# A change to a kernel

A Trainium2 kernel in raw Bass. Each change is traced through the code before it is run; then its result is given, and at the end why.

## The inputs

The reference program's inputs, by name, type and shape:

~~~text
x: float32 [2048, 64]
adj: int32 [2048, 2048]
L0_gnn_Qw: float32 [64, 512]
L0_gnn_Qb: float32 [512]
L0_gnn_Kw: float32 [64, 512]
L0_gnn_Kb: float32 [512]
L0_gnn_Vw: float32 [64, 512]
L0_gnn_Vb: float32 [512]
L0_gnn_a: float32 [8, 1024, 8]
L0_gnn_Pw: float32 [512, 64]
L0_gnn_Pb: float32 [64]
L1_gnn_w_k: float32 [64, 8]
L1_gnn_w_q: float32 [64, 8]
L2_gnn_W: float32 [64, 64]
L2_gnn_a: float32 [128, 1]
~~~

## The kernel

This version passes the check below. Parts that the changes do not touch are left out, as marked.

~~~python
import math
from contextlib import ExitStack
import concourse.bass as bass
from concourse import mybir
P = 128
ALU = mybir.AluOpType
ACT = mybir.ActivationFunctionType
AX = mybir.AxisListType
F32 = mybir.dt.float32
BF16 = mybir.dt.bfloat16
U8 = mybir.dt.uint8
I32 = mybir.dt.int32
LN_EPS = 1e-5
NORM_EPS = 1e-12
BALL_EPS = 1e-7
SLOPE = 0.2
MASKED = -9e15
def gnn_stack(nc, x_d, adj_d, Qw, Qb, Kw, Kb, Vw, Vb, a_rel, Pw, Pb, w_k, w_q, W2, a2, out_d):
    N, D = x_d.shape
    NT = N // P
    H = a_rel.shape[2]
    DM = Qw.shape[1]
    DC = DM // P
    REL = 2
    E = w_k.shape[1]
    HALF = 512
    TW = 2 * HALF
    NB = N // TW
    PARTS = 3
    DA = D + 1
    DX = D + 2
    RING = 16
    BLOCKS = N // HALF
    PER_HEAD = BLOCKS * NT
    PAIR = 2 * PER_HEAD
    SLOTS = 4
    NQ = 2 * REL * H
    ctx = ExitStack()
    with ctx:
        def sb(name, shape, dt=F32):
            return ctx.enter_context(nc.sbuf_tensor(name, shape, dt))
        big = sb("big", [P, NT * N])
        mask = sb("mask", [P, NT, N], U8)
# ... lines 44 to 46 left out
        work = sb("work", [P, NT, D])
# ... lines 48 to 50 left out
        stat = sb("stat", [P, 8, NT])
        small = sb("small", [P, 64])
# ... lines 53 to 63 left out
        def part(n, shape=None):
            v = big[:, at[0]:at[0] + n]
            at[0] += n
            return v
# ... lines 68 to 78 left out
        split = part(NQ * PARTS * NT // 2).bitcast(BF16).rearrange("p (q c t) -> p q c t", q=NQ, c=PARTS)
# ... lines 80 to 88 left out
        NADJ = RING * HALF * 2 // N
        eT = big[:, :].rearrange("p (t n) -> p t n", t=NT)
        Q_PART, K_PART = (0, 1, 0, 2, 0, 1), (0, 0, 1, 0, 2, 1)
        ER = len(Q_PART) * E
# ... lines 93 to 95 left out
        KQ = NT * 2 * E
# ... lines 97 to 101 left out
        Y = [y[:, :, :], h[:, :, 0:D], y[:, :, :], h[:, :, 0:D]]
        APPS = len(Y)
        TB = HALF // P
        at[0] = 0
        lhs3 = part(N)
        rden = part(N)
        rdis = part(N)
        NW = 8
        wA = part(NW * HALF).rearrange("p (r n) -> p r n", r=NW)
        wB = part(NW * HALF).rearrange("p (r n) -> p r n", r=NW)
        wC = part(NW * HALF).rearrange("p (r n) -> p r n", r=NW)
        wD = part(NW * HALF).rearrange("p (r n) -> p r n", r=NW)
        assert at[0] <= NT * N
        at[0] = 3 * N
        g3 = part(2 * NT * DX).rearrange("p (v t d) -> p v t d", v=2, t=NT)
        at[0] = 3 * N
        z = part(NT * DX).rearrange("p (t d) -> p t d", t=NT)
        w3 = part(NT * D).rearrange("p (t d) -> p t d", t=NT)
        ps = ctx.enter_context(nc.psum_tensor("ps", [P, 8, HALF], F32))
        psb = ps[:, :, :].rearrange("p b n -> p (b n)").bitcast(BF16).rearrange("p (b n) -> p b n", b=8)
        split_d = nc.dram_tensor("split_scratch", [NQ, PARTS, N], BF16, kind="Internal").ap()
        split2_d = nc.dram_tensor("split2_scratch", [4, PARTS, N], BF16, kind="Internal").ap()
        m_d = nc.dram_tensor("max_scratch", [H, N], F32, kind="Internal").ap()
        m2_d = nc.dram_tensor("max2_scratch", [1, N], F32, kind="Internal").ap()
        vp_d = nc.dram_tensor("value_scratch", [H, P, NT * DA], F32, kind="Internal").ap()
        names = """x_in w_in a_in l12_in rows_in staged0 staged1 valued0 valued1 rows_out split_out m_out vp_out
            out_done ids ids2 ones dve_chain act_chain pool_chain
            adj_turned adj_copied adj_copied_b ln_var ln_std h_ready h_turned hT_ready
            w_turned w_copied wa_done wall_ready s_done s_read mx_done mx_read mxrow mxb m_ready split_ready
            split_turned split_copied m_turned m_copied vw_done vw_ready vp_done vp_read vp_ones
            scores scores_seen selected relus leaked shifted weights products acc_free
            out_turned out_taken half_sums quarter_sums head_sums x_ready norm_sq norm_rt kq_done kq_ready kqn_done kqn_read big_ready
            kq_t big_b big_s big_bias e_scores e_exp e_masked e_products y_read y_turned y_ready y_products
            ops2 wh_done wh_ready s2_done x2 den dis den_c dis_c logs ratio ratioc un l1 l2 art scl scl_e wgt wgt_pool wm3 turned3 mirrored sums
            z_read z_turned z_ready v_sq v_rt th_in th sec_done g_ready g_turned g_read""".split()
        s = {n: ctx.enter_context(nc.semaphore(n)) for n in names}
        adj_in = [ctx.enter_context(nc.semaphore(f"adj_in{n}")) for n in range(NADJ)]
        staged = [s["staged0"], s["staged1"]]
        valued = [s["valued0"], s["valued1"]]
        STAGED = 16 * (4 * 2 + 1)
        def bc(v, n=D):
            return v.unsqueeze(2).to_broadcast([P, NT, n])
        def row_group(op, b, g, r0, n):
            return op[32 * g + r0:32 * g + r0 + n, b, :]
        block = ctx.enter_context(nc.Block())
        @block.sync
        def _(sp):
            def stage(b, sq, s2q, m_row):
                sp.dma_start(mrow[:, b, :], m_row.to_broadcast([P, N])).then_inc(staged[b], 16)
                for g in range(4):
                    sp.dma_start(row_group(op_l, b, g, 0, PARTS), s2q(g // 2)).then_inc(staged[b], 16)
                    sp.dma_start(row_group(op_r, b, g, PARTS, PARTS), sq(g // 2)).then_inc(staged[b], 16)
            def stage_values(b, v_src):
                sp.dma_start(vst[:, b, :, :].rearrange("p t d -> p (t d)"), v_src).then_inc(valued[b], 16)
# ... lines 156 to 178 left out
            def stage_head(b, head):
                stage(b, lambda r: split_d[bass.ds(head + r * H, 1), :, :].rearrange("o c n -> (o c) n"),
                      lambda r: split_d[bass.ds(head + (REL + r) * H, 1), :, :].rearrange("o c n -> (o c) n"),
                      m_d[bass.ds(head, 1), :])
            def values(head):
                return vp[:, head, :, :].rearrange("p t d -> p (t d)")
# ... lines 185 to 205 left out
            sp.wait_ge(s["m_out"], 32)
            sp.dma_start(mrow[:, 0, :], m2_d[0:1, :].to_broadcast([P, N])).then_inc(s["ops2"], 16)
            sp.wait_ge(s["rows_out"], 16 * (NQ * PARTS * NT // P + 2))
            sp.wait_ge(s["ones"], 5)
            for g in range(4):
                sp.dma_start(row_group(op_l, 0, g, 0, PARTS), split2_d[2 + g // 2, :, :]).then_inc(s["ops2"], 16)
                sp.dma_start(row_group(op_r, 0, g, PARTS, PARTS), split2_d[g // 2, :, :]).then_inc(s["ops2"], 16)
            sp.wait_ge(s["x_ready"], 4)
            sp.dma_start(out_d.rearrange("(t p) d -> p t d", p=P), x[:, :, :]).then_inc(s["out_done"], 16)
            sp.wait_ge(s["out_done"], 16)
        TILES0 = H * PER_HEAD
        ADJ_FIRST = 3
        PROLOGUE = ([("adj", t) for t in range(ADJ_FIRST)] + [("hT", 0)]
                    + [("value", 0), ("value", 1), ("adj", 3), ("value", 2), ("value", 3), ("adj", 4), ("value", 4),
                       ("adj", 5), ("max", 0), ("value", 5), ("max", 1), ("value", 6), ("max", 2), ("value", 7)]
                    + [x for t in range(6, NT) for x in ([("value", t + 2)] if t + 2 < NT else []) + [("adj", t)]])
        TILES1 = [(2 * jp + w, b) for jp in range(NT // 2) for b in range(NB) for w in range(2)]
        n1 = len(TILES1)
        POOL_SUMS = [t for t in range(NT) if t % 4 != 3]
        TILES3 = [(jt, c) for jt in range(NT) for c in range(jt // (HALF // P), BLOCKS)[::-1 if jt else 1]]
        n3 = len(TILES3)
        MIRROR = [c > jt // (HALF // P) for jt, c in TILES3]
        MIRRORS = [sum(MIRROR[:k + 1]) for k in range(n3)]
        LAG_T, LAG_M, LAG_S = 5, 6, 7
        SHARE = 3
        on_pool = [m % SHARE == SHARE - 1 for m in range(n3)]
        POOLED = [sum(on_pool[:m + 1]) for m in range(n3)]
        LAG_E = 3
        LAG_W, LAG_P = 5, 7
        @block.gpsimd
        def _(pool):
            for t in range(NADJ):
                pool.dma_start(adjb[:, t, :], adj_d[t * P:(t + 1) * P, :]).then_inc(adj_in[t], 16)
            pool.memset(ident[:, :], 0.0).then_inc(s["ids"], 1)
            pool.memset(identb[:, :], 0.0).then_inc(s["ids"], 1)
            pool.wait_ge(s["ids"], 2)
            for m in (ident, identb):
                pool.affine_select(out=m[:, :], in_=m[:, :], compare_op=ALU.not_equal, fill=1.0, base=0,
                                   pattern=[[-1, P]], channel_multiplier=1).then_inc(s["ids2"], 1)
            pool.memset(op_l[:, :, :], 1.0).then_inc(s["ones"], 1)
            pool.memset(op_r[:, :, :], 1.0).then_inc(s["ones"], 1)
            pool.memset(onesf[:, :], 1.0).then_inc(s["ones"], 1)
            for t in range(NADJ, NT):
                pool.wait_ge(s["adj_turned"], 2 * (t - NADJ + 1))
                pool.dma_start(adjb[:, t % NADJ, :], adj_d[t * P:(t + 1) * P, :])\
                    .then_inc(adj_in[t % NADJ], 16)
            def shift(k, kk, b):
                i0 = kk // NT % BLOCKS * HALF
                pool.wait_ge(s["leaked"], k + 1)
                pool.tensor_tensor(ring[:, kk % RING, :], ring[:, kk % RING, :], mrow[:, b, i0:i0 + HALF],
                                   ALU.subtract).then_inc(s["shifted"], 1)
            with pool.Fori(0, H // 2) as i:
                for kk in range(PAIR):
                    shift(i * PAIR + kk, kk, kk // PER_HEAD)
            for t in POOL_SUMS:
                v = per_head[:, t, :, :]
                n = POOL_SUMS.index(t)
                pool.wait_ge(s["out_taken"], t + 1)
                pool.tensor_tensor(v[:, 0:4, :], v[:, 0:4, :], v[:, 4:8, :], ALU.add).then_inc(s["half_sums"], 1)
                pool.wait_ge(s["half_sums"], n + 1)
                pool.tensor_tensor(v[:, 0:2, :], v[:, 0:2, :], v[:, 2:4, :], ALU.add).then_inc(s["quarter_sums"], 1)
                pool.wait_ge(s["quarter_sums"], n + 1)
                pool.tensor_tensor(y[:, t, :], v[:, 0, :], v[:, 1, :], ALU.add).then_inc(s["head_sums"], 1)
            pool.wait_ge(s["big_bias"], 1)
            pool.wait_ge(s["e_products"], n1 // 2)
            pool.memset(op_l[:, :, :], 1.0).then_inc(s["ones"], 1)
            pool.memset(op_r[:, :, :], 1.0).then_inc(s["ones"], 1)
            for kk in range(PER_HEAD):
                shift(TILES0 + kk, kk, 0)
            for k in range(n3 + 3):
                m = k - 3
                if m >= 0 and on_pool[m]:
                    u = m % NW
                    pool.wait_ge(s["scl_e"], m + 1)
                    pool.wait_ge(s["art"], m + 1)
                    pool.tensor_tensor(wD[:, u, :], wD[:, u, :], wB[:, u, :], ALU.mult).then_inc(s["wgt_pool"], 1)
                if k < n3:
                    u = k % NW
                    pool.wait_ge(s["logs"], 2 * k + 2)
                    pool.tensor_tensor(wB[:, u, :], wB[:, u, :], wA[:, u, :], ALU.subtract).then_inc(s["ratio"], 1)
                if 1 <= k <= n3:
                    u = (k - 1) % NW
                    pool.wait_ge(s["l2"], k)
                    pool.tensor_tensor(wD[:, u, :], wD[:, u, :], wC[:, u, :], ALU.subtract).then_inc(s["art"], 1)
        @block.vector
        def _(dve):
            chain = [0]
            def link(ins):
                chain[0] += 1
                ins.then_inc(s["dve_chain"], 1)
                dve.wait_ge(s["dve_chain"], chain[0])
            def ts(out, in_, s1, s2, o0, o1=None):
                if o1 is None:
                    return dve.tensor_scalar(out, in_, s1, None, o0)
                return dve.tensor_scalar(out, in_, s1, s2, o0, o1)
            def tt(out, a, b, op):
                return dve.tensor_tensor(out, a, b, op)
            roots = [0]
            def root(dst, var):
                ts(stat[:, 4, :], var, 1.0, None, ALU.mult).then_inc(s["ln_var"], 1)
                roots[0] += 1
                dve.wait_ge(s["ln_std"], roots[0])
                link(dve.reciprocal(stat[:, 6, :], stat[:, 5, :]))
                link(tt(stat[:, 6, :], stat[:, 6, :], var, ALU.mult))
                link(tt(stat[:, 6, :], stat[:, 6, :], stat[:, 5, :], ALU.add))
                link(ts(stat[:, 6, :], stat[:, 6, :], 0.5, None, ALU.mult))
                link(dve.reciprocal(dst, stat[:, 6, :]))
            def center(v):
                link(dve.reduce_sum(stat[:, 0, :], v, AX.X))
                link(ts(stat[:, 0, :], stat[:, 0, :], 1.0 / D, None, ALU.mult))
                link(tt(work[:, :, :], v, bc(stat[:, 0, :]), ALU.subtract))
            def sum_squares(dst, v, scratch):
                link(tt(scratch, v, v, ALU.mult))
                link(dve.reduce_sum(dst, scratch, AX.X))
            def layer_norm(last=True):
                center(x[:, :, :])
                sum_squares(stat[:, 1, :], work[:, :, :], h[:, :, 0:D])
                link(ts(stat[:, 1, :], stat[:, 1, :], 1.0 / D, LN_EPS, ALU.mult, ALU.add))
                root(stat[:, 2, :], stat[:, 1, :])
                link(tt(work[:, :, :], work[:, :, :], bc(stat[:, 2, :]), ALU.mult))
                r = ts(h[:, :, 0:D], work[:, :, :], 0.0, None, ALU.max)
                if last:
                    r.then_inc(s["h_ready"], 1)
                else:
                    link(r)
            def split3(src, rem, dst):
                link(dve.tensor_copy(dst[:, :, 0, :], src))
                link(tt(rem, src, dst[:, :, 0, :], ALU.subtract))
                link(dve.tensor_copy(dst[:, :, 1, :], rem))
                link(tt(rem, rem, dst[:, :, 1, :], ALU.subtract))
                dve.tensor_copy(dst[:, :, 2, :], rem).then_inc(s["split_ready"], 1)
            def copy_h(n, rows):
                dve.wait_ge(s["h_turned"], n)
                dve.tensor_copy(hT[0:rows, 0:N // 2], ps[0:rows, 0:2, :].rearrange("p b n -> p (b n)"))\
                    .then_inc(s["hT_ready"], 1)
# ... lines 341 to 359 left out
            RH = REL * H
            dve.reduce_max(small[:, 0:RH], s_nat[:, RH:2 * RH, :], AX.X).then_inc(s["mx_done"], 1)
            dve.wait_ge(s["mx_read"], 1)
            link(dve.reduce_max(small[0:RH, 20:21], ps[0:RH, 7, 0:P], AX.X))
            ts(small[0:RH, 24:24 + RH], ident[0:RH, 0:RH], small[0:RH, 20:21], None, ALU.mult).then_inc(s["mxrow"], 1)
            dve.wait_ge(s["mxb"], 1)
            link(dve.tensor_copy(small[:, 40:40 + RH], ps[:, 7, P:P + RH]))
            link(tt(m_nat, s_nat[:, 0:RH, :], small[:, 40:40 + RH].unsqueeze(2).to_broadcast([P, RH, NT]), ALU.add))
            link(ts(m_tmp, m_nat, SLOPE, None, ALU.mult))
            link(tt(m_nat, m_nat, m_tmp, ALU.max))
            tt(m_tmp[:, 0:H, :], m_nat[:, 0:H, :], m_nat[:, H:RH, :], ALU.max).then_inc(s["m_ready"], 1)
            dve.wait_ge(s["split_turned"], 1)
            dve.tensor_copy(splitT[:, 0:2 * HALF], psb[:, 4, :])
# ... lines 373 to 375 left out
            HB = NT // 2
# ... lines 377 to 380 left out
            def select(k, kk):
                jt, i0 = kk % NT, kk // NT % BLOCKS * HALF
                dve.wait_ge(s["scores"], k + 1)
                dve.sem_inc(s["scores_seen"], 1)
                dve.copy_predicated(ps[:, kk % SLOTS, :], mask[:, jt, i0:i0 + HALF], ps[:, 4 + kk % 2, :])\
                    .then_inc(s["selected"], 1)
            def leak(k, kk):
                r = ring[:, kk % RING, :]
                dve.wait_ge(s["relus"], k + 1)
                dve.scalar_tensor_tensor(r, ps[:, kk % SLOTS, :], SLOPE, r, ALU.mult, ALU.add)\
                    .then_inc(s["leaked"], 1)
            def take_sums(k, kk, head):
                blk = kk // NT
                dve.wait_ge(s["products"], k + 1)
                dst = outT[0:DA, bass.ds(head, 1), :] if not isinstance(head, int) else outT[0:DA, head:head + 1, :]
                i0 = blk % BLOCKS * HALF
                dve.tensor_copy(dst.rearrange("p o n -> p (o n)")[:, i0:i0 + HALF], ps[0:DA, 6 + blk % 2, :])\
                    .then_inc(s["acc_free"], 1)
            def tiles(base, n, head0, carried, drain):
                for kk in range(n + (LAG_P + 2 if drain else 0)):
                    if kk < n:
                        select(base + kk, kk)
                    if (kk >= 1 or carried) and kk - 1 < n:
                        leak(base + kk - 1, kk - 1)
                    e = kk - LAG_P - 1
                    if e % NT == NT - 1 and (e >= 0 or carried) and e < n:
                        if e == NT - 1 and not carried and n == PAIR:
                            dve.wait_ge(s["vp_out"], 16 * (H - 2))
                            for b in range(2):
                                dve.wait_ge(valued[b], 16)
                        take_sums(base + e, e, head0 + e // PER_HEAD)
# ... lines 412 to 437 left out
            link(ts(stat[:, 2, :], stat[:, 2, :], 1.0 / NORM_EPS, None, ALU.min))
            tt(h[:, :, 0:D], work[:, :, :], bc(stat[:, 2, :]), ALU.mult).then_inc(s["h_ready"], 1)
            copy_h(2, DA)
            dve.wait_ge(s["kqn_done"], 1)
# ... lines 442 to 454 left out
            dve.reduce_max(small[:, 0:2], stat[:, 0:2, :].rearrange("p a t -> p (a t)").rearrange("p (t w) -> p w t", w=2),
                           AX.X).then_inc(s["mx_done"], 1)
            dve.wait_ge(s["kq_t"], 1)
            dve.tensor_copy(qT[0:ER, :].rearrange("p (b n) -> p b n", b=2), psb[0:ER, 0:2, :]).then_inc(s["kq_ready"], 1)
            dve.wait_ge(s["big_ready"], 1)
            link(dve.reduce_max(small[0:1, 2:4], ps[0:1, 5, 0:2 * P].rearrange("p (w n) -> p w n", w=2), AX.X))
            tt(small[0:1, 4:5], small[0:1, 2:3], small[0:1, 3:4], ALU.mult).then_inc(s["big_b"], 1)
            dve.wait_ge(s["big_s"], 1)
            ts(small[:, 6:7], ps[:, 5, 2 * P:2 * P + 1], -1.0, None, ALU.mult).then_inc(s["big_bias"], 1)
            for k in range(n1):
                jt, b = TILES1[k]
                e = eT[:, jt, b * TW:(b + 1) * TW]
                dve.wait_ge(s["e_exp"], k + 1)
                tt(e, e, mask[:, jt, b * TW:(b + 1) * TW], ALU.mult).then_inc(s["e_masked"], 1)
            def take_y(n, c):
                dve.wait_ge(s["y_turned"], n * BLOCKS + c + 1)
# ... lines 471 to 496 left out
            copy_h(3, DA)
            dve.wait_ge(s["s2_done"], 1)
            s2v = s_nat[:, 0:4, :]
            dve.memset(s2v[:, 0:1, :], 0.0)
# ... lines 501 to 503 left out
            split3(s2v, s_rem[:, 0:4, :], split[:, 0:4, :, :])
            dve.reduce_max(small[:, 0:1], s_nat[:, 3, :], AX.X).then_inc(s["mx_done"], 1)
            dve.wait_ge(s["mx_read"], 2)
            dve.reduce_max(small[0:1, 20:21], ps[0:1, 4, 0:P], AX.X).then_inc(s["mxrow"], 1)
            dve.wait_ge(s["mxb"], 2)
            link(dve.tensor_copy(small[:, 40:41], ps[:, 4, P:P + 1]))
            link(ts(m_nat[:, 0, :], s_nat[:, 1, :], small[:, 40:41], None, ALU.add))
            link(ts(m_tmp[:, 1, :], m_nat[:, 0, :], SLOPE, None, ALU.mult))
            tt(m_tmp[:, 0, :], m_nat[:, 0, :], m_tmp[:, 1, :], ALU.max).then_inc(s["m_ready"], 1)
            dve.wait_ge(s["split_turned"], 2)
            dve.tensor_copy(splitT[0:96, 0:2 * P], psb[0:96, 0, 0:2 * P]).then_inc(s["split_copied"], 1)
            dve.wait_ge(s["m_turned"], 2)
            dve.tensor_copy(mT[0:NT, :], ps[0:NT, 4, 0:P]).then_inc(s["m_copied"], 1)
            dve.memset(vst[:, 0, :, D:DA], 1.0)
            dve.wait_ge(s["wh_done"], 1)
            dve.tensor_copy(vst[:, 0, :, 0:D], ps[:, 6:8, :].rearrange("p b (t d) -> p (b t) d", d=D))\
                .then_inc(s["wh_ready"], 1)
            tiles(TILES0, PER_HEAD, 0, False, True)
            dve.wait_ge(s["out_turned"], NT + 1)
            v = ps[:, 0:4, :].rearrange("p b (t d) -> p (b t) d", d=P)
            link(dve.reciprocal(stat[:, 3, :], v[:, :, D]))
            link(tt(y[:, :, :], v[:, :, 0:D], bc(stat[:, 3, :]), ALU.mult))
            ts(work[:, :, :], y[:, :, :], 0.0, None, ALU.min).then_inc(s["x2"], 1)
            link(dve.scalar_tensor_tensor(x[:, :, :], y[:, :, :], 0.0, x[:, :, :], ALU.max, ALU.add))
            dve.wait_ge(s["x2"], 2)
            link(dve.scalar_tensor_tensor(x[:, :, :], work[:, :, :], 1.0, x[:, :, :], ALU.subtract, ALU.add))
            layer_norm(last=False)
            link(tt(work[:, :, :], h[:, :, 0:D], h[:, :, 0:D], ALU.mult))
            link(dve.reduce_sum(h[:, :, DA:DX].rearrange("p t o -> p (t o)"), work[:, :, :], AX.X))
            for v in range(2):
                ts(g3[:, v, :, 0:D], h[:, :, 0:D], -2.0, None, ALU.mult)
                dve.memset(g3[:, v, :, D + v:D + v + 1], 1.0)
                r = dve.tensor_copy(g3[:, v, :, D + 1 - v:D + 2 - v], h[:, :, DA:DX])
            r.then_inc(s["h_ready"], 1)
            dve.wait_ge(s["h_turned"], 4)
            dve.tensor_copy(lhs3[0:DX, :], ps[0:DX, 0:4, :].rearrange("p b n -> p (b n)")).then_inc(s["g_read"], 1)
            dve.wait_ge(s["g_turned"], 2)
            dve.tensor_copy(rdis[0:DX, :], ps[0:DX, 0:4, :].rearrange("p b n -> p (b n)")).then_inc(s["g_read"], 1)
            LO, HI = 2.0 * math.log(BALL_EPS), 2.0 * math.log(1.0 - 1e-5)
            def mask3(m):
                u, (jt, c) = m % NW, TILES3[m]
                tt(wC[:, u, :], wD[:, u, :], mask[:, jt, c * HALF:(c + 1) * HALF], ALU.mult).then_inc(s["wm3"], 1)
            for k in range(n3 + LAG_M):
                m = k - 4
                if 0 <= m < n3 and on_pool[m]:
                    dve.wait_ge(s["wgt_pool"], POOLED[m])
                    mask3(m)
                if k >= LAG_M and MIRROR[k - LAG_M]:
                    m = k - LAG_M
                    u, (jt, c) = m % NW, TILES3[m]
                    j0 = c * (HALF // P)
                    dve.wait_ge(s["turned3"], MIRRORS[m])
                    tt(wA[:, u, :].rearrange("p (j n) -> p j n", n=P),
                       ps[:, 2 + MIRRORS[m] % 2, :].rearrange("p (j n) -> p j n", n=P),
                       mask[:, j0:j0 + HALF // P, jt * P:(jt + 1) * P], ALU.mult).then_inc(s["mirrored"], 1)
                if k < n3:
                    u = k % NW
                    if k >= NW:
                        dve.wait_ge(s["sums"], k - NW + 1)
                    dve.wait_ge(s["den"], k + 1)
                    ts(wA[:, u, :], ps[:, 0, :], BALL_EPS, None, ALU.max).then_inc(s["den_c"], 1)
                    dve.wait_ge(s["dis"], k + 1)
                    ts(wB[:, u, :], ps[:, 1, :], BALL_EPS, None, ALU.max)\
                        .then_inc(s["dis_c"], 1)
                if 2 <= k < n3 + 2:
                    u = (k - 2) % NW
                    dve.wait_ge(s["un"], k - 1)
                    dve.wait_ge(s["ratioc"], k - 1)
                    dve.scalar_tensor_tensor(wB[:, u, :], wB[:, u, :], -0.5, wA[:, u, :], ALU.mult, ALU.subtract)\
                        .then_inc(s["scl"], 1)
                if 1 <= k <= n3:
                    u = (k - 1) % NW
                    dve.wait_ge(s["ratio"], k)
                    ts(wB[:, u, :], wB[:, u, :], LO, HI, ALU.max, ALU.min).then_inc(s["ratioc"], 1)
                m = k - 3
                if 0 <= m < n3 and not on_pool[m]:
                    u = m % NW
                    dve.wait_ge(s["scl_e"], m + 1)
                    dve.wait_ge(s["art"], m + 1)
                    tt(wD[:, u, :], wD[:, u, :], wB[:, u, :], ALU.mult).then_inc(s["wgt"], 1)
                    dve.wait_ge(s["wgt"], m + 1 - POOLED[m])
                    mask3(m)
            dve.wait_ge(s["sums"], n3)
            dve.tensor_copy(yT[0:DX, 0:TW], ps[0:DX, 4:6, :].rearrange("p b n -> p (b n)")).then_inc(s["y_read"], 1)
            dve.wait_ge(s["z_turned"], 1)
            link(dve.tensor_copy(z[:, :, :], ps[:, 0:4, :].rearrange("p b (t d) -> p (b t) d", d=P)[:, :, 0:DX]))
            hf, n2 = h[:, :, 0:D], h[:, :, DA:DX].rearrange("p t o -> p (t o)")
            S2, S1, S3 = z[:, :, 0:D], z[:, :, D], z[:, :, DA]
            def dot(dst, a, b):
                link(tt(w3[:, :, :], a, b, ALU.mult))
                link(dve.reduce_sum(dst, w3[:, :, :], AX.X))
            beta, c2 = stat[:, 0, :], stat[:, 1, :]
            link(ts(beta, n2, -1.0, 1.0, ALU.mult, ALU.add))
            link(ts(c2, beta, BALL_EPS, None, ALU.max))
            dot(stat[:, 2, :], hf, S2)
            link(dve.scalar_tensor_tensor(stat[:, 2, :], stat[:, 2, :], -2.0, S1, ALU.mult, ALU.add))
            link(tt(stat[:, 2, :], stat[:, 2, :], S3, ALU.add))
            link(tt(work[:, :, :], hf, bc(stat[:, 2, :]), ALU.mult))
            link(tt(y[:, :, :], S2, bc(beta), ALU.mult))
            link(tt(y[:, :, :], y[:, :, :], work[:, :, :], ALU.subtract))
            link(ts(y[:, :, :], y[:, :, :], 0.5, None, ALU.mult))
            dot(stat[:, 3, :], y[:, :, :], y[:, :, :])
            link(ts(stat[:, 3, :], stat[:, 3, :], 1e-30, None, ALU.max))
            root(stat[:, 7, :], stat[:, 3, :])
            link(tt(stat[:, 6, :], stat[:, 6, :], c2, ALU.mult))
            link(ts(stat[:, 6, :], stat[:, 6, :], BALL_EPS, None, ALU.max))
            link(dve.reciprocal(stat[:, 7, :], stat[:, 6, :]))
            link(tt(stat[:, 7, :], stat[:, 7, :], c2, ALU.mult))
            dve.reciprocal(stat[:, 3, :], stat[:, 7, :]).then_inc(s["th_in"], 1)
            dve.wait_ge(s["th"], 1)
            link(tt(stat[:, 5, :], stat[:, 5, :], stat[:, 7, :], ALU.mult))
            link(tt(y[:, :, :], y[:, :, :], bc(stat[:, 5, :]), ALU.mult))
            dot(stat[:, 2, :], hf, y[:, :, :])
            dot(stat[:, 3, :], y[:, :, :], y[:, :, :])
            link(ts(stat[:, 2, :], stat[:, 2, :], 2.0, 1.0, ALU.mult, ALU.add))
            link(tt(stat[:, 4, :], stat[:, 2, :], stat[:, 3, :], ALU.add))
            link(tt(stat[:, 3, :], stat[:, 3, :], n2, ALU.mult))
            link(tt(stat[:, 2, :], stat[:, 2, :], stat[:, 3, :], ALU.add))
            link(ts(stat[:, 2, :], stat[:, 2, :], BALL_EPS, None, ALU.max))
            link(dve.reciprocal(stat[:, 2, :], stat[:, 2, :]))
            link(tt(stat[:, 4, :], stat[:, 4, :], stat[:, 2, :], ALU.mult))
            link(tt(stat[:, 2, :], beta, stat[:, 2, :], ALU.mult))
            link(tt(work[:, :, :], hf, bc(stat[:, 4, :]), ALU.mult))
            link(tt(y[:, :, :], y[:, :, :], bc(stat[:, 2, :]), ALU.mult))
            link(tt(x[:, :, :], x[:, :, :], work[:, :, :], ALU.add))
            tt(x[:, :, :], x[:, :, :], y[:, :, :], ALU.add).then_inc(s["x_ready"], 4)
        @block.scalar
        def _(act):
            def root(n):
                act.wait_ge(s["ln_var"], n)
                act.activation(stat[:, 5, :], stat[:, 4, :], ACT.Sqrt).then_inc(s["ln_std"], 1)
            def copy_h(n, rows):
                act.wait_ge(s["h_turned"], n)
                act.activation(hT[0:rows, N // 2:N], ps[0:rows, 2:4, :].rearrange("p b n -> p (b n)"), ACT.Copy)\
                    .then_inc(s["hT_ready"], 1)
            HB = NT // 2
            def adj_out(t, w):
                act.wait_ge(s["adj_turned"], 2 * t + w + 1)
                act.activation(mask[:, w * HB:(w + 1) * HB, t * P:(t + 1) * P],
                               psb[:, (2 * (t % 2) if t >= ADJ_FIRST else 2) + w, :].rearrange("p (j n) -> p j n", n=P),
                               ACT.Copy).then_inc(s["adj_copied_b"], 1)
            def value_out(t):
                act.wait_ge(s["vp_done"], t + 1)
                act.activation(vp[:, :, t, 0:D], ps[:, 5 + t % 2, :].rearrange("p (h d) -> p h d", h=H), ACT.Copy)\
                    .then_inc(s["vp_read"], 1)
            for kind, t in PROLOGUE:
# ... lines 650 to 658 left out
            def tiles(base, n, carried, drain):
                for kk in range(n + (LAG_W if drain else 0)):
                    if kk < n:
                        k = base + kk
                        act.wait_ge(s["selected"], k + 1)
                        if kk >= RING or carried:
                            act.wait_ge(s["products"], k - RING + 1)
                        act.activation(ring[:, kk % RING, :], ps[:, kk % SLOTS, :], ACT.Relu, scale=1.0 - SLOPE)\
                            .then_inc(s["relus"], 1)
                    m = kk - LAG_W
                    if m >= 0 or carried:
                        act.wait_ge(s["shifted"], base + m + 1)
                        act.activation(ring[:, m % RING, :], ring[:, m % RING, :], ACT.Exp).then_inc(s["weights"], 1)
# ... lines 672 to 674 left out
            tiles(TILES0, 0, True, True)
            root(2)
            root(3)
            copy_h(2, DA)
            act.wait_ge(s["kq_t"], 2)
            act.activation(kT[0:ER, :].rearrange("p (b n) -> p b n", b=2), psb[0:ER, 2:4, :], ACT.Copy)\
                .then_inc(s["kq_ready"], 1)
            act.wait_ge(s["big_b"], 1)
            act.activation(small[0:1, 5:6], small[0:1, 4:5], ACT.Sqrt, scale=1.0 / E).then_inc(s["big_b"], 1)
            act.wait_ge(s["big_bias"], 1)
            for k in range(n1):
                (jt, b), p2 = TILES1[k], k % 2
                act.wait_ge(s["e_scores"], k + 1)
                act.activation(eT[:, jt, b * TW:(b + 1) * TW], ps[:, 2 * p2:2 * p2 + 2, :].rearrange("p b n -> p (b n)"),
                               ACT.Exp, bias=small[:, 6:7], scale=1.0 / math.sqrt(E)).then_inc(s["e_exp"], 1)
            for n in range(APPS):
                for c in range(BLOCKS):
                    if n == 0:
                        act.wait_ge(s["e_products"], n1 // 2)
                    else:
                        act.wait_ge(s["y_products"], (n - 1) * BLOCKS + c + 1)
                    act.activation(yT[:, c * HALF:(c + 1) * HALF], ps[:, 4 + c, :], ACT.Copy)\
                        .then_inc(s["y_read"], 1)
            root(4)
            copy_h(3, DA)
            tiles(TILES0, PER_HEAD, False, True)
            act.wait_ge(s["x2"], 1)
            act.activation(work[:, :, :], work[:, :, :], ACT.Exp).then_inc(s["x2"], 1)
            root(5)
            act.preload_act_table_set("natural_log_exp_and_others")
            act.wait_ge(s["g_turned"], 1)
            act.activation(rden[0:DX, :], ps[0:DX, 4:8, :].rearrange("p b n -> p (b n)"), ACT.Copy)\
                .then_inc(s["g_read"], 1)
            for k in range(n3 + 2):
                if k < n3:
                    u = k % NW
                    act.wait_ge(s["den_c"], k + 1)
                    act.activation(wA[:, u, :], wA[:, u, :], ACT.Ln).then_inc(s["logs"], 1)
                    act.wait_ge(s["dis_c"], k + 1)
                    act.activation(wB[:, u, :], wB[:, u, :], ACT.Ln).then_inc(s["logs"], 1)
                if 1 <= k <= n3:
                    u = (k - 1) % NW
                    act.wait_ge(s["ratioc"], k)
                    act.activation(wC[:, u, :], wB[:, u, :], ACT.Exp, scale=0.5).then_inc(s["un"], 1)
                    act.wait_ge(s["un"], k)
                    act.activation(wD[:, u, :], wC[:, u, :], ACT.Ln, bias=1.0).then_inc(s["l1"], 1)
                    act.wait_ge(s["l1"], k)
                    act.activation(wC[:, u, :], wC[:, u, :], ACT.Ln, bias=1.0, scale=-1.0).then_inc(s["l2"], 1)
                if k >= 2:
                    u = (k - 2) % NW
                    act.wait_ge(s["scl"], k - 1)
                    act.activation(wB[:, u, :], wB[:, u, :], ACT.Exp).then_inc(s["scl_e"], 1)
            act.wait_ge(s["sums"], n3)
            act.activation(yT[0:DX, TW:N], ps[0:DX, 6:8, :].rearrange("p b n -> p (b n)"), ACT.Copy).then_inc(s["y_read"], 1)
            root(6)
            act.wait_ge(s["th_in"], 1)
            act.activation(stat[:, 5, :], stat[:, 3, :], ACT.Tanh).then_inc(s["th"], 1)
        @block.tensor
        def _(pe):
            def turn(dst_bank, src, rows, sem, n=NT):
                for t in range(n):
                    r = pe.transpose(ps[0:rows, dst_bank + t // 4, t % 4 * P:(t % 4 + 1) * P], src(t), ident[:, :])
                r.then_inc(sem, 1)
            pe.wait_ge(s["ids2"], 2)
            pe.wait_ge(s["w_in"], 16 * 6)
# ... lines 740 to 743 left out
            RH = REL * H
            HB = NT // 2
# ... lines 746 to 785 left out
            def value_rows(t):
                pe.wait_ge(s["vw_ready"], 1)
                if t >= 2:
                    pe.wait_ge(s["vp_read"], t - 1)
                pe.matmul(ps[:, 5 + t % 2, :], hT[0:DA, t * P:(t + 1) * P], wload[:, 2, :], start=True, stop=True)\
                    .then_inc(s["vp_done"], 1)
            def maxima(step):
                if step == 0:
                    pe.wait_ge(s["mx_done"], 1)
                    pe.transpose(ps[0:RH, 7, 0:P], small[:, 0:RH], ident[:, :]).then_inc(s["mx_read"], 1)
                elif step == 1:
                    pe.wait_ge(s["mxrow"], 1)
# ... lines 798 to 819 left out
            def score(k, kk, carried):
                jt, i0, b = kk % NT, kk // NT % BLOCKS * HALF, kk // PER_HEAD
                if kk >= SLOTS or carried:
                    pe.wait_ge(s["leaked"], k - SLOTS + 1)
                if kk >= 2 or carried:
                    pe.wait_ge(s["selected"], k - 1)
                for r, bank in ((0, kk % SLOTS), (1, 4 + kk % 2)):
                    p0 = 32 * (2 * r + kk % 2)
                    m = pe.matmul(ps[:, bank, :], op_l[p0:p0 + 2 * PARTS, b, jt * P:(jt + 1) * P],
                                  op_r[p0:p0 + 2 * PARTS, b, i0:i0 + HALF], start=True, stop=True)
                m.then_inc(s["scores"], 1)
            def aggregate(k, kk, acc, carried, step):
                jt, blk, b = kk % NT, kk // NT, kk // PER_HEAD
                if kk % PER_HEAD == 0 and step is not None:
                    pe.wait_ge(valued[b], (step + 1) * 16)
                pe.wait_ge(s["weights"], k + 1)
                if jt == 0 and (blk >= 2 or carried):
                    pe.wait_ge(s["acc_free"], acc + blk - 1)
                pe.matmul(ps[0:DA, 6 + blk % 2, :], vst[:, b, jt, :], ring[:, kk % RING, :],
                          start=(jt == 0), stop=(jt == NT - 1)).then_inc(s["products"], 1)
            def tiles(base, n, step, acc, carried, drain):
                for kk in range(n + (LAG_P if drain else 0)):
                    if kk < n:
                        if kk % PER_HEAD == 0 and step is not None:
                            pe.wait_ge(staged[kk // PER_HEAD], (step + 1) * STAGED)
                        score(base + kk, kk, carried)
                    mm = kk - LAG_P
                    if mm >= 0:
                        aggregate(base + mm, mm, acc, carried, step)
                    elif carried:
                        aggregate(base + mm, mm + PAIR, acc - 2 * BLOCKS, carried, None)
# ... lines 851 to 880 left out
            pe.wait_ge(s["big_b"], 2)
            pe.matmul(ps[:, 5, 2 * P:2 * P + 1], onesf[0:1, :], small[0:1, 5:6], start=True, stop=True).then_inc(s["big_s"], 1)
            pe.wait_ge(s["kq_ready"], 2)
            for k in range(n1 + LAG_E):
# ... lines 885 to 902 left out
            def turn_y(n, c):
                pe.wait_ge(s["y_read"], n * BLOCKS + c + 1)
                if n >= 1:
                    pe.wait_ge(s["y_ready"], (n - 1) * BLOCKS + c + 1)
                for j in range(TB):
                    r = pe.transpose(ps[:, c, j * P:(j + 1) * P], yT[:, (c * TB + j) * P:(c * TB + j + 1) * P], ident[:, :])
                r.then_inc(s["y_turned"], 1)
# ... lines 910 to 933 left out
            for t in range(NT):
                m = pe.matmul(ps[:, 5, 16 + 2 * t:18 + 2 * t], hT[0:D, t * P:(t + 1) * P], w2a[:, :], start=True, stop=True)
            m.then_inc(s["s2_done"], 1)
            pe.wait_ge(s["mx_done"], 3)
            pe.transpose(ps[0:1, 4, 0:P], small[:, 0:1], ident[:, :]).then_inc(s["mx_read"], 1)
            pe.wait_ge(s["mxrow"], 2)
            pe.matmul(ps[:, 4, P:P + 1], onesf[0:1, :], small[0:1, 20:21], start=True, stop=True).then_inc(s["mxb"], 1)
            pe.wait_ge(s["split_ready"], 2)
            flat2 = split[:, 0:4, :, :].rearrange("p q c t -> p (q c t)")
# ... lines 943 to 947 left out
            for t in range(NT):
                m = pe.matmul(ps[:, 6 + t // 8, t % 8 * D:(t % 8 + 1) * D], hT[0:D, t * P:(t + 1) * P], w2[:, :],
                              start=True, stop=True)
            m.then_inc(s["wh_done"], 1)
            pe.wait_ge(s["m_copied"], 2)
            pe.wait_ge(s["ops2"], 16 * 9)
            pe.wait_ge(s["wh_ready"], 1)
            tiles(TILES0, PER_HEAD, None, H * BLOCKS, False, True)
            pe.wait_ge(s["acc_free"], (H + 1) * BLOCKS)
            for t in range(NT):
                r = pe.transpose(ps[:, t // 4, t % 4 * P:t % 4 * P + DA], outT[0:DA, 0, t * P:(t + 1) * P],
                                 ident[0:DA, 0:DA])
            r.then_inc(s["out_turned"], 1)
            pe.wait_ge(s["h_ready"], 4)
            turn(0, lambda t: h[:, t, :], DX, s["h_turned"])
            turn(4, lambda t: g3[:, 0, t, :], DX, s["g_turned"])
            pe.wait_ge(s["g_read"], 2)
            turn(0, lambda t: g3[:, 1, t, :], DX, s["g_turned"])
            pe.wait_ge(s["g_read"], 3)
            for k in range(n3 + LAG_S):
                if k < n3:
                    jt, c = TILES3[k]
                    for bank, rhs, sem, read in ((0, rden, s["den"], s["den_c"]), (1, rdis, s["dis"], s["dis_c"])):
                        if k >= 1:
                            pe.wait_ge(read, k)
                        pe.matmul(ps[:, bank, :], lhs3[0:DX, jt * P:(jt + 1) * P], rhs[0:DX, c * HALF:(c + 1) * HALF],
                                  start=True, stop=True).then_inc(sem, 1)
                m = k - LAG_T
                if 0 <= m < n3 and MIRROR[m]:
                    if on_pool[m]:
                        pe.wait_ge(s["wgt_pool"], POOLED[m])
                    else:
                        pe.wait_ge(s["wgt"], m + 1 - POOLED[m])
                    if MIRRORS[m] > 2:
                        pe.wait_ge(s["mirrored"], MIRRORS[m] - 2)
                    for j in range(HALF // P):
                        r = pe.transpose(ps[:, 2 + MIRRORS[m] % 2, j * P:(j + 1) * P], wD[:, m % NW, j * P:(j + 1) * P],
                                         ident[:, :])
                    r.then_inc(s["turned3"], 1)
                m = k - LAG_S
                if m >= 0:
                    u, (jt, c) = m % NW, TILES3[m]
                    pe.wait_ge(s["wm3"], m + 1)
                    r = pe.matmul(ps[0:DX, 4 + c, :], h[:, jt, :], wC[:, u, :], start=(jt == 0),
                                  stop=(jt == (c + 1) * (HALF // P) - 1))
                    if MIRROR[m]:
                        pe.wait_ge(s["mirrored"], MIRRORS[m])
                        for j in range(HALF // P):
                            r = pe.matmul(ps[0:DX, 4 + jt * P // HALF, jt * P % HALF:jt * P % HALF + P],
                                          h[:, c * (HALF // P) + j, :], wA[:, u, j * P:(j + 1) * P],
                                          start=False, stop=False)
                    r.then_inc(s["sums"], 1)
            pe.wait_ge(s["y_read"], APPS * BLOCKS + 2)
            for t in range(NT):
                r = pe.transpose(ps[:, t // 4, t % 4 * P:t % 4 * P + DX], yT[0:DX, t * P:(t + 1) * P], ident[0:DX, 0:DX])
            r.then_inc(s["z_turned"], 1)
_INS = ['x', 'adj', 'L0_gnn_Qw', 'L0_gnn_Qb', 'L0_gnn_Kw', 'L0_gnn_Kb', 'L0_gnn_Vw', 'L0_gnn_Vb', 'L0_gnn_a',
        'L0_gnn_Pw', 'L0_gnn_Pb', 'L1_gnn_w_k', 'L1_gnn_w_q', 'L2_gnn_W', 'L2_gnn_a']
def kernel(**inputs):
# ... lines 1007 to 1012 left out
    for name in _INS:
        a = _np.ascontiguousarray(inputs[name])
        arrays[f"in_{name}_dram"] = a
        args.append(nc.dram_tensor(f"in_{name}_dram", a.shape, _mybir.dt.from_np(a.dtype), kind="ExternalInput").ap())
    out = nc.dram_tensor("out_dram", inputs["x"].shape, _mybir.dt.float32, kind="ExternalOutput").ap()
# ... lines 1018 to 1021 left out
~~~

## The check

Each version is built for the chip and then run in the instruction-level simulator with its race detector on. The run must end, and the outputs must be finite and agree with the reference within bounds. A version can fail by a data race, a semaphore race, a deadlock, NaN or inf, wrong values, a read of memory that it has not written, or a refusal by the build. The simulator fills memory that was never written with NaN and refuses most reads of bytes that still belong to an earlier tile. The race detector takes semaphore waits and drains, with what follows from them, as order. Queue order serves between TensorE's matmuls and transposes, except in the row-tile case below; on another engine it does not order a compute instruction's write after an earlier compute instruction's read, whatever the distance. It also counts as data races, when nothing orders them, two engines on one PSUM bank and 32-partition quadrant, reads included; two matmuls from different row tiles of one tiling mode into one bank and quadrant; and two Pool instructions in which different Q7 cores both read or both write the same 16 partitions, the cores being counted from each operand's start partition. A wait on an engine's compute instruction covers its earlier compute instructions. Most reads of SBUF or PSUM bytes last written under another tensor's name are refused, padding included.

## Change 1, to the kernel above

~~~diff
--- before.py
+++ after.py
@@ -132,8 +132,8 @@
             scores scores_seen selected relus leaked shifted weights products acc_free
             out_turned out_taken half_sums quarter_sums head_sums x_ready norm_sq norm_rt kq_done kq_ready kqn_done kqn_read big_ready
             kq_t big_b big_s big_bias e_scores e_exp e_masked e_products y_read y_turned y_ready y_products
-            ops2 wh_done wh_ready s2_done x2 den dis den_c dis_c logs ratio ratioc un l1 l2 art scl scl_e wgt wgt_pool wm3 turned3 mirrored sums
-            z_read z_turned z_ready v_sq v_rt th_in th sec_done g_ready g_turned g_read""".split()
+            ops2 wh_done wh_ready s2_done x2 den dis den_c dis_c logs ratio ratioc un l1 l2 art scl scl_e wgt wm3 turned3 mirrored sums
+            z_read z_turned z_ready v_sq v_rt th_in th sec_done beta_ready s2_scaled v_ready h_dot coef_ready h_scaled g_turned g_read g_read_b""".split()
         s = {n: ctx.enter_context(nc.semaphore(n)) for n in names}
         adj_in = [ctx.enter_context(nc.semaphore(f"adj_in{n}")) for n in range(NADJ)]
         staged = [s["staged0"], s["staged1"]]
@@ -226,10 +226,7 @@
         n3 = len(TILES3)
         MIRROR = [c > jt // (HALF // P) for jt, c in TILES3]
         MIRRORS = [sum(MIRROR[:k + 1]) for k in range(n3)]
-        LAG_T, LAG_M, LAG_S = 5, 6, 7
-        SHARE = 3
-        on_pool = [m % SHARE == SHARE - 1 for m in range(n3)]
-        POOLED = [sum(on_pool[:m + 1]) for m in range(n3)]
+        LAG_T, LAG_M, LAG_S = 4, 5, 6
         LAG_E = 3
         LAG_W, LAG_P = 5, 7
         @block.gpsimd
@@ -272,21 +269,22 @@
             pool.memset(op_r[:, :, :], 1.0).then_inc(s["ones"], 1)
             for kk in range(PER_HEAD):
                 shift(TILES0 + kk, kk, 0)
-            for k in range(n3 + 3):
-                m = k - 3
-                if m >= 0 and on_pool[m]:
-                    u = m % NW
-                    pool.wait_ge(s["scl_e"], m + 1)
-                    pool.wait_ge(s["art"], m + 1)
-                    pool.tensor_tensor(wD[:, u, :], wD[:, u, :], wB[:, u, :], ALU.mult).then_inc(s["wgt_pool"], 1)
+            for k in range(n3 + 1):
                 if k < n3:
                     u = k % NW
                     pool.wait_ge(s["logs"], 2 * k + 2)
                     pool.tensor_tensor(wB[:, u, :], wB[:, u, :], wA[:, u, :], ALU.subtract).then_inc(s["ratio"], 1)
-                if 1 <= k <= n3:
+                if k >= 1:
                     u = (k - 1) % NW
                     pool.wait_ge(s["l2"], k)
                     pool.tensor_tensor(wD[:, u, :], wD[:, u, :], wC[:, u, :], ALU.subtract).then_inc(s["art"], 1)
+            hf = h[:, :, 0:D]
+            pool.wait_ge(s["beta_ready"], 1)
+            pool.tensor_tensor(y[:, :, :], z[:, :, 0:D], bc(stat[:, 0, :]), ALU.mult).then_inc(s["s2_scaled"], 1)
+            pool.wait_ge(s["v_ready"], 1)
+            pool.tensor_tensor(work[:, :, :], hf, y[:, :, :], ALU.mult).then_inc(s["h_dot"], 1)
+            pool.wait_ge(s["coef_ready"], 1)
+            pool.tensor_tensor(work[:, :, :], hf, bc(stat[:, 4, :]), ALU.mult).then_inc(s["h_scaled"], 1)
         @block.vector
         def _(dve):
             chain = [0]
@@ -535,19 +533,12 @@
                 dve.memset(g3[:, v, :, D + v:D + v + 1], 1.0)
                 r = dve.tensor_copy(g3[:, v, :, D + 1 - v:D + 2 - v], h[:, :, DA:DX])
             r.then_inc(s["h_ready"], 1)
-            dve.wait_ge(s["h_turned"], 4)
-            dve.tensor_copy(lhs3[0:DX, :], ps[0:DX, 0:4, :].rearrange("p b n -> p (b n)")).then_inc(s["g_read"], 1)
-            dve.wait_ge(s["g_turned"], 2)
-            dve.tensor_copy(rdis[0:DX, :], ps[0:DX, 0:4, :].rearrange("p b n -> p (b n)")).then_inc(s["g_read"], 1)
+            for dst, bank, sem, n in ((lhs3, 0, s["h_turned"], 4), (rden, 4, s["g_turned"], 1), (rdis, 0, s["g_turned"], 2)):
+                dve.wait_ge(sem, n)
+                dve.tensor_copy(dst[0:DX, 0:TW], ps[0:DX, bank:bank + 2, :].rearrange("p b n -> p (b n)"))\
+                    .then_inc(s["g_read"], 1)
             LO, HI = 2.0 * math.log(BALL_EPS), 2.0 * math.log(1.0 - 1e-5)
-            def mask3(m):
-                u, (jt, c) = m % NW, TILES3[m]
-                tt(wC[:, u, :], wD[:, u, :], mask[:, jt, c * HALF:(c + 1) * HALF], ALU.mult).then_inc(s["wm3"], 1)
             for k in range(n3 + LAG_M):
-                m = k - 4
-                if 0 <= m < n3 and on_pool[m]:
-                    dve.wait_ge(s["wgt_pool"], POOLED[m])
-                    mask3(m)
                 if k >= LAG_M and MIRROR[k - LAG_M]:
                     m = k - LAG_M
                     u, (jt, c) = m % NW, TILES3[m]
@@ -575,14 +566,14 @@
                     u = (k - 1) % NW
                     dve.wait_ge(s["ratio"], k)
                     ts(wB[:, u, :], wB[:, u, :], LO, HI, ALU.max, ALU.min).then_inc(s["ratioc"], 1)
-                m = k - 3
-                if 0 <= m < n3 and not on_pool[m]:
-                    u = m % NW
+                if 3 <= k < n3 + 3:
+                    m = k - 3
+                    u, (jt, c) = m % NW, TILES3[m]
                     dve.wait_ge(s["scl_e"], m + 1)
                     dve.wait_ge(s["art"], m + 1)
                     tt(wD[:, u, :], wD[:, u, :], wB[:, u, :], ALU.mult).then_inc(s["wgt"], 1)
-                    dve.wait_ge(s["wgt"], m + 1 - POOLED[m])
-                    mask3(m)
+                    dve.wait_ge(s["wgt"], m + 1)
+                    tt(wC[:, u, :], wD[:, u, :], mask[:, jt, c * HALF:(c + 1) * HALF], ALU.mult).then_inc(s["wm3"], 1)
             dve.wait_ge(s["sums"], n3)
             dve.tensor_copy(yT[0:DX, 0:TW], ps[0:DX, 4:6, :].rearrange("p b n -> p (b n)")).then_inc(s["y_read"], 1)
             dve.wait_ge(s["z_turned"], 1)
@@ -593,40 +584,46 @@
                 link(tt(w3[:, :, :], a, b, ALU.mult))
                 link(dve.reduce_sum(dst, w3[:, :, :], AX.X))
             beta, c2 = stat[:, 0, :], stat[:, 1, :]
-            link(ts(beta, n2, -1.0, 1.0, ALU.mult, ALU.add))
+            yy = small[:, 40:40 + NT]
+            ts(beta, n2, -1.0, 1.0, ALU.mult, ALU.add).then_inc(s["beta_ready"], 1)
+            dve.wait_ge(s["beta_ready"], 1)
             link(ts(c2, beta, BALL_EPS, None, ALU.max))
             dot(stat[:, 2, :], hf, S2)
             link(dve.scalar_tensor_tensor(stat[:, 2, :], stat[:, 2, :], -2.0, S1, ALU.mult, ALU.add))
             link(tt(stat[:, 2, :], stat[:, 2, :], S3, ALU.add))
             link(tt(work[:, :, :], hf, bc(stat[:, 2, :]), ALU.mult))
-            link(tt(y[:, :, :], S2, bc(beta), ALU.mult))
+            dve.wait_ge(s["s2_scaled"], 1)
             link(tt(y[:, :, :], y[:, :, :], work[:, :, :], ALU.subtract))
-            link(ts(y[:, :, :], y[:, :, :], 0.5, None, ALU.mult))
-            dot(stat[:, 3, :], y[:, :, :], y[:, :, :])
-            link(ts(stat[:, 3, :], stat[:, 3, :], 1e-30, None, ALU.max))
+            ts(y[:, :, :], y[:, :, :], 0.5, None, ALU.mult).then_inc(s["v_ready"], 1)
+            dve.wait_ge(s["v_ready"], 1)
+            dot(yy, y[:, :, :], y[:, :, :])
+            link(ts(stat[:, 3, :], yy, 1e-30, None, ALU.max))
             root(stat[:, 7, :], stat[:, 3, :])
             link(tt(stat[:, 6, :], stat[:, 6, :], c2, ALU.mult))
             link(ts(stat[:, 6, :], stat[:, 6, :], BALL_EPS, None, ALU.max))
             link(dve.reciprocal(stat[:, 7, :], stat[:, 6, :]))
             link(tt(stat[:, 7, :], stat[:, 7, :], c2, ALU.mult))
             dve.reciprocal(stat[:, 3, :], stat[:, 7, :]).then_inc(s["th_in"], 1)
+            dve.wait_ge(s["h_dot"], 1)
+            link(dve.reduce_sum(stat[:, 2, :], work[:, :, :], AX.X))
             dve.wait_ge(s["th"], 1)
             link(tt(stat[:, 5, :], stat[:, 5, :], stat[:, 7, :], ALU.mult))
-            link(tt(y[:, :, :], y[:, :, :], bc(stat[:, 5, :]), ALU.mult))
-            dot(stat[:, 2, :], hf, y[:, :, :])
-            dot(stat[:, 3, :], y[:, :, :], y[:, :, :])
+            link(tt(stat[:, 2, :], stat[:, 2, :], stat[:, 5, :], ALU.mult))
+            link(tt(stat[:, 3, :], yy, stat[:, 5, :], ALU.mult))
+            link(tt(stat[:, 3, :], stat[:, 3, :], stat[:, 5, :], ALU.mult))
             link(ts(stat[:, 2, :], stat[:, 2, :], 2.0, 1.0, ALU.mult, ALU.add))
             link(tt(stat[:, 4, :], stat[:, 2, :], stat[:, 3, :], ALU.add))
             link(tt(stat[:, 3, :], stat[:, 3, :], n2, ALU.mult))
             link(tt(stat[:, 2, :], stat[:, 2, :], stat[:, 3, :], ALU.add))
             link(ts(stat[:, 2, :], stat[:, 2, :], BALL_EPS, None, ALU.max))
             link(dve.reciprocal(stat[:, 2, :], stat[:, 2, :]))
-            link(tt(stat[:, 4, :], stat[:, 4, :], stat[:, 2, :], ALU.mult))
+            tt(stat[:, 4, :], stat[:, 4, :], stat[:, 2, :], ALU.mult).then_inc(s["coef_ready"], 1)
             link(tt(stat[:, 2, :], beta, stat[:, 2, :], ALU.mult))
-            link(tt(work[:, :, :], hf, bc(stat[:, 4, :]), ALU.mult))
+            link(tt(stat[:, 2, :], stat[:, 2, :], stat[:, 5, :], ALU.mult))
             link(tt(y[:, :, :], y[:, :, :], bc(stat[:, 2, :]), ALU.mult))
-            link(tt(x[:, :, :], x[:, :, :], work[:, :, :], ALU.add))
-            tt(x[:, :, :], x[:, :, :], y[:, :, :], ALU.add).then_inc(s["x_ready"], 4)
+            link(tt(x[:, :, :], x[:, :, :], y[:, :, :], ALU.add))
+            dve.wait_ge(s["h_scaled"], 1)
+            tt(x[:, :, :], x[:, :, :], work[:, :, :], ALU.add).then_inc(s["x_ready"], 4)
         @block.scalar
         def _(act):
             def root(n):
@@ -681,6 +678,7 @@
                 .then_inc(s["kq_ready"], 1)
             act.wait_ge(s["big_b"], 1)
             act.activation(small[0:1, 5:6], small[0:1, 4:5], ACT.Sqrt, scale=1.0 / E).then_inc(s["big_b"], 1)
+            act.preload_act_table_set("natural_log_exp_and_others")
             act.wait_ge(s["big_bias"], 1)
             for k in range(n1):
                 (jt, b), p2 = TILES1[k], k % 2
@@ -696,15 +694,17 @@
                     act.activation(yT[:, c * HALF:(c + 1) * HALF], ps[:, 4 + c, :], ACT.Copy)\
                         .then_inc(s["y_read"], 1)
             root(4)
+            act.preload_act_table_set("natural_log_exp_and_others")
             copy_h(3, DA)
             tiles(TILES0, PER_HEAD, False, True)
             act.wait_ge(s["x2"], 1)
             act.activation(work[:, :, :], work[:, :, :], ACT.Exp).then_inc(s["x2"], 1)
             root(5)
             act.preload_act_table_set("natural_log_exp_and_others")
-            act.wait_ge(s["g_turned"], 1)
-            act.activation(rden[0:DX, :], ps[0:DX, 4:8, :].rearrange("p b n -> p (b n)"), ACT.Copy)\
-                .then_inc(s["g_read"], 1)
+            for dst, bank, sem, n in ((lhs3, 2, s["h_turned"], 4), (rden, 6, s["g_turned"], 1), (rdis, 2, s["g_turned"], 2)):
+                act.wait_ge(sem, n)
+                act.activation(dst[0:DX, TW:N], ps[0:DX, bank:bank + 2, :].rearrange("p b n -> p (b n)"), ACT.Copy)\
+                    .then_inc(s["g_read_b"], 1)
             for k in range(n3 + 2):
                 if k < n3:
                     u = k % NW
@@ -961,9 +961,11 @@
             pe.wait_ge(s["h_ready"], 4)
             turn(0, lambda t: h[:, t, :], DX, s["h_turned"])
             turn(4, lambda t: g3[:, 0, t, :], DX, s["g_turned"])
-            pe.wait_ge(s["g_read"], 2)
+            pe.wait_ge(s["g_read"], 1)
+            pe.wait_ge(s["g_read_b"], 1)
             turn(0, lambda t: g3[:, 1, t, :], DX, s["g_turned"])
             pe.wait_ge(s["g_read"], 3)
+            pe.wait_ge(s["g_read_b"], 3)
             for k in range(n3 + LAG_S):
                 if k < n3:
                     jt, c = TILES3[k]
@@ -974,10 +976,7 @@
                                   start=True, stop=True).then_inc(sem, 1)
                 m = k - LAG_T
                 if 0 <= m < n3 and MIRROR[m]:
-                    if on_pool[m]:
-                        pe.wait_ge(s["wgt_pool"], POOLED[m])
-                    else:
-                        pe.wait_ge(s["wgt"], m + 1 - POOLED[m])
+                    pe.wait_ge(s["wgt"], m + 1)
                     if MIRRORS[m] > 2:
                         pe.wait_ge(s["mirrored"], MIRRORS[m] - 2)
                     for j in range(HALF // P):
~~~

### Trace

1. The diff, hunk by hunk.
 - Names: `wgt_pool` and `g_ready` go; `beta_ready`, `s2_scaled`, `v_ready`, `h_dot`, `coef_ready`, `h_scaled` and `g_read_b` come.
 - Lags: `LAG_T, LAG_M, LAG_S` become 4, 5, 6; `on_pool` and `POOLED` go.
 - Pool: the third-layer product leaves; three tail products arrive, writing `y`, `work`, `work`, and reading `z`, `h`, `y`, `stat[:, 0]`, `stat[:, 4]`.
 - DVE: it copies the low halves (`0:TW`) of `lhs3`, `rden`, `rdis` from banks 0-1, 4-5, 0-1. `mask3` is inlined. The tail is rewritten with `yy = small[:, 40:56]`, and several `link` calls become plain increments.
 - ACT: two extra table preloads; it copies the high halves from banks 2-3, 6-7, 2-3.
 - PE: waits on `g_read` and `g_read_b`; the transposes wait for `wgt` at m + 1.

2. PSUM handover of the three operands. Here N = 2048, TW = 1024, DX = 66. PE fills banks 0-3, increments `h_turned`, then fills banks 4-7. DVE reads banks 0-1 and ACT banks 2-3, both after `h_turned` 4. Could `turn(0, g3[:, 1])` overwrite a half still being read? PE first waits for `g_read` 1 and `g_read_b` 1, and both queues do `lhs3` first, so both halves are out. Before scoring, PE waits for 3 and 3, which covers `rden` and `rdis` and frees all eight banks. No two engines share a bank here.

3. SBUF under those copies. `lhs3`, `rden`, `rdis` occupy the first 3N columns of `big`; `g3` starts at 3N, so they are disjoint from it. ACT newly writes halves of `lhs3` and `rdis`. Older users of these bytes are upstream of `h_turned` 4: PE waited for `h_ready` 4 from DVE and, before that, for `acc_free` and the weights. PE then reads bytes that both engines have written and signalled.

4. Third-layer lags. n3 = 4·(4+3+2+1) = 40.
 - At DVE iteration k, the mirror of m = k-5 waits for `turned3`. PE does that at its iteration k-1, after scores needing `den_c`, `dis_c` k-1, which DVE reached at iteration k-2. `wgt` of m was issued at DVE iteration m+3 = k-2.
 - PE's sum for m at iteration m+6 needs `wm3` (DVE m+3) and `mirrored` (DVE m+5).
 - For k = 8, DVE waits for `sums` 1, from PE iteration 6, which needs DVE only through iteration 5.
 - Last trip: DVE ends at k = 44 with m = 39; PE ends at k = 45 with m = 39.
 No cycle appears.

5. Slot reuse with eight slots. Is `wA[:, u]` overwritten by the mirror while Pool or DVE still reads it? `turned3` follows `wgt`, which follows `scl_e`, hence `scl`, hence `ratioc` and `ratio`, so both readers are done. `wD` and `wC` are renewed for k only after `den_c` k+1, behind `sums` k-7; PE's transposes precede that sum on its queue. DVE waits for `wgt` at m+1 before reading the new `wD`. The reuse is ordered, and removing the Pool share drops only its own waits.

6. First tail product on Pool. DVE copies `z` under `link`, then increments `beta_ready` from the write of `stat[:, 0]`. Pool waits for it, reads `z` and beta, and writes `y`. Earlier DVE users of `y` are covered by that wait. DVE touches `y` again only after `s2_scaled` 1. Pool's operands are all SBUF, legal given that it has no PSUM access. DVE itself waits for `beta_ready` before `c2` reads beta.

7. Second tail product. `ts(y, y, 0.5).then_inc(v_ready)` is followed by DVE's own wait on `v_ready`, so `dot(yy, ...)` sees finished `y`. Pool writes `work` after that, when DVE's subtraction reading `work` has been linked. `dot` uses `w3`, not `work`, and both engines only read `y`. DVE reduces `work` after `h_dot` 1. `yy` columns 40:56 are written by `reduce_sum` before any read, and the old uses of 40:44 were linked.

8. Third tail product, and the instruction that signals it:
 `tt(stat[:, 4, :], stat[:, 4, :], stat[:, 2, :], ALU.mult).then_inc(s["coef_ready"], 1)`
 It was formerly inside `link(...)`, whose wait on `dve_chain` stood between it and its successor. The successor is:
 `link(tt(stat[:, 2, :], beta, stat[:, 2, :], ALU.mult))`
 The first reads `stat[:, 2, :]`; the second writes the same 16 columns on all 128 partitions. Does anything order that write after the read? A `dve.wait_ge(s["coef_ready"], 1)` would, as `beta_ready` and `v_ready` have theirs, but DVE has none; only Pool waits on `coef_ready`. The `link` around the second waits after it is issued, too late for this pair. The preceding `link(dve.reciprocal(...))` completes before the first read and says nothing about its end.

9. Can DVE queue order close it? The check does not let queue order on DVE put a write after an earlier read, at any distance. The Trainium skill's Vector engine page describes a drain between DVE operations but calls it a start-to-start gap and not a data-visibility fence; the check counts only waits and drains as order. Nor does any other engine's wait lie between the two. The pair is an unordered read and write of `stat[:, 2, :]` on every schedule.

10. Remaining tail. `work` is rewritten by Pool after `coef_ready`, when DVE's reduction of `work` was linked; DVE reads it after `h_scaled`. `y` is scaled after `h_dot`, so Pool's read of it is over. `stat[:, 4]` is not written again after Pool starts reading it. `th_in` is followed by work on `stat[:, 2]` and by the `th` wait, touching neither `stat[:, 3]` nor `stat[:, 7]` early. The ACT preloads touch no tensor, and each later Sqrt would need its own set; the Trainium skill's ScalarE page says a load is placed before each activation that needs one.

11. `kernel`, `maxima`, `take_y`, `features` and `adj_in_rows` are partly left out, and nothing here turns on them. The algebra (scaling dots by `stat[:, 5]` once or twice, and `y` at the end) matches the old formulas, so values should hold. One fault stands: the write of `stat[:, 2, :]` right after an unwaited DVE read of it. The forecast is a data race.

Verdict before the run: it fails with a data race (chance of passing: 4 in 100).

### Result

The version passed the check.

## Why change 1 passed

A near version failed with a data race:

~~~text
RaceCondition: Single-core race (core 0)
READ(big) without proper synchronization with prior op WRITE(big) which is DVE instruction #1722, but this READ is only synchronized with DVE instructions through #1721.
Prior Instruction I-4318 : DVE TensorTensor wait:S[wgt_pool]>=13 out=[dt.float32@big_set+17408:[[32768, 128], [1, 512]]] in=[dt.float32@big_set+21504:[[32768, 128], [1, 512]], dt.uint8@mask_set+30208:[[32768, 128], [1, 512]]] op=AluOpType.mult  update:S[wm3]++1
[cut]
~~~

From that version to this one (the hunks that bear on the fault; 11 others are left out):

~~~diff
--- before.py
+++ after.py
@@ -227,8 +227,5 @@
         MIRROR = [c > jt // (HALF // P) for jt, c in TILES3]
         MIRRORS = [sum(MIRROR[:k + 1]) for k in range(n3)]
-        LAG_T, LAG_M, LAG_S = 5, 6, 7
-        SHARE = 3
-        on_pool = [m % SHARE == SHARE - 1 for m in range(n3)]
-        POOLED = [sum(on_pool[:m + 1]) for m in range(n3)]
+        LAG_T, LAG_M, LAG_S = 4, 5, 6
         LAG_E = 3
         LAG_W, LAG_P = 5, 7
@@ -536,17 +534,10 @@
                 r = dve.tensor_copy(g3[:, v, :, D + 1 - v:D + 2 - v], h[:, :, DA:DX])
             r.then_inc(s["h_ready"], 1)
-            dve.wait_ge(s["h_turned"], 4)
-            dve.tensor_copy(lhs3[0:DX, :], ps[0:DX, 0:4, :].rearrange("p b n -> p (b n)")).then_inc(s["g_read"], 1)
-            dve.wait_ge(s["g_turned"], 2)
-            dve.tensor_copy(rdis[0:DX, :], ps[0:DX, 0:4, :].rearrange("p b n -> p (b n)")).then_inc(s["g_read"], 1)
+            for dst, bank, sem, n in ((lhs3, 0, s["h_turned"], 4), (rden, 4, s["g_turned"], 1), (rdis, 0, s["g_turned"], 2)):
+                dve.wait_ge(sem, n)
+                dve.tensor_copy(dst[0:DX, 0:TW], ps[0:DX, bank:bank + 2, :].rearrange("p b n -> p (b n)"))\
+                    .then_inc(s["g_read"], 1)
             LO, HI = 2.0 * math.log(BALL_EPS), 2.0 * math.log(1.0 - 1e-5)
-            def mask3(m):
-                u, (jt, c) = m % NW, TILES3[m]
-                tt(wC[:, u, :], wD[:, u, :], mask[:, jt, c * HALF:(c + 1) * HALF], ALU.mult).then_inc(s["wm3"], 1)
             for k in range(n3 + LAG_M):
-                m = k - 5
-                if 0 <= m < n3 and on_pool[m]:
-                    dve.wait_ge(s["wgt_pool"], POOLED[m])
-                    mask3(m)
                 if k >= LAG_M and MIRROR[k - LAG_M]:
                     m = k - LAG_M
@@ -576,12 +567,12 @@
                     dve.wait_ge(s["ratio"], k)
                     ts(wB[:, u, :], wB[:, u, :], LO, HI, ALU.max, ALU.min).then_inc(s["ratioc"], 1)
-                m = k - 3
-                if 0 <= m < n3 and not on_pool[m]:
-                    u = m % NW
+                if 3 <= k < n3 + 3:
+                    m = k - 3
+                    u, (jt, c) = m % NW, TILES3[m]
                     dve.wait_ge(s["scl_e"], m + 1)
                     dve.wait_ge(s["art"], m + 1)
                     tt(wD[:, u, :], wD[:, u, :], wB[:, u, :], ALU.mult).then_inc(s["wgt"], 1)
-                    dve.wait_ge(s["wgt"], m + 1 - POOLED[m])
-                    mask3(m)
+                    dve.wait_ge(s["wgt"], m + 1)
+                    tt(wC[:, u, :], wD[:, u, :], mask[:, jt, c * HALF:(c + 1) * HALF], ALU.mult).then_inc(s["wm3"], 1)
             dve.wait_ge(s["sums"], n3)
             dve.tensor_copy(yT[0:DX, 0:TW], ps[0:DX, 4:6, :].rearrange("p b n -> p (b n)")).then_inc(s["y_read"], 1)
~~~

The riskiest point is PE's `pe.wait_ge(s["wm3"], m + 1)`, which counts masks but names no tile. It proves tile m's mask only if DVE issues masks in tile order. The changed loop does: each trip multiplies into `wD`, waits `dve.wait_ge(s["wgt"], m + 1)` and masks that same m.

The near version masked pooled tiles at `m = k - 5` and the others at `m = k - 3`. The message's mask offset 30208 = 14·2048 + 3·512 is tile 38; its output 17408 is slot 6 of `wC`, and `wgt_pool`>=13 fits, 38 being the thirteenth pooled tile. DVE masks tile 39 at k = 42 and tile 38 at k = 43. So `wm3` reaches 39 from tiles 0 to 37 and 39, and PE's matmul may read `wC` one DVE instruction early: #1721 against #1722. The reader is likely that matmul; the message is cut. Earlier pooled tiles were covered by other waits, such as `pe.wait_ge(read, k)`; tile 38 is summed when scores have ended.

The kernel before change 1 used `k - 4` ahead of the `k - 3` mask, which kept tile order. The deciding rule, a counting wait proving only its count, comes from the code and message.

On a chip. No chip run of this version is shown, and a pass in the simulator leaves that open.

The trace in hindsight. The forecast was wrong. Steps 8 and 9 made `stat[:, 2, :]`, read by the `coef_ready` product and rewritten by `link(tt(stat[:, 2, :], beta, stat[:, 2, :], ALU.mult))`, a certain race. The printed pair has no wait between, and the check as worded would not let DVE order serve a write after a read, yet the run reported nothing. Why is not shown; the second instruction also reads those bytes itself, which may matter, but no run tests it. "On every schedule" was more than the evidence held.

Step 9 reported the Trainium skill's account of the drain fairly. The page adds that a next operation that is not held starts before the pipe empties, so the drain does not show this pair ordered. The danger measured there is a stale read after a write; it reports none for a write after a read.

Step 7 gives the old columns of `small` as 40:44. With eight heads RH is 16, so the first layer used 40:56, all of `yy`; those uses were linked too, so the conclusion of the step stands.

Steps 4 and 5 named `wm3` or the `wgt` waits, but never asked whether `wm3` rises in tile order. The removed `m = k - 4` branch and the inlined mask show that it does.

To carry over. When a change moves or merges producers that share one counting semaphore, list the increments in issue order through the last trips and check that count m + 1 still implies item m, especially after other covering waits have ended.
